# A change to a kernel

A Trainium2 kernel in raw Bass. Each change is traced through the code before it is run; then its result is given, and at the end why.

## The inputs

From the reference program:

~~~python
kernel_name = 'mk_adaln_d1_jaxref_r4_683526'
_drawn_inputs = setup_inputs
def setup_inputs(seed: int=0):
    np.random.seed(seed)
    _w = jnp.asarray
    def _L0_attn_setup():
        import jax, jax.numpy as jnp
        import numpy as np
        import math
        B, T, E = (1, 512, 256)
        H = 16
        D = E // H
        L = 64
        key = jax.random.key(seed)
        ks = jax.random.split(key, 7)
        s = lambda fan: 1.0 / math.sqrt(fan)
        return {'hidden_states': jax.random.normal(ks[0], (B, T, E), dtype=jnp.float32), 'Wq': jax.random.normal(ks[1], (E, E), dtype=jnp.float32) * s(E), 'Wk_down': jax.random.normal(ks[2], (L, E), dtype=jnp.float32) * s(E), 'Wv_down': jax.random.normal(ks[3], (L, E), dtype=jnp.float32) * s(E), 'q_to_latent': jax.random.normal(ks[4], (H, D, L), dtype=jnp.float32) * s(D), 'v_up': jax.random.normal(ks[5], (H, L, D), dtype=jnp.float32) * s(L), 'Wout': jax.random.normal(ks[6], (E, E), dtype=jnp.float32) * s(E)}
    _L0_attn_in = _L0_attn_setup()
    def _L0_ffn_setup():
        import jax, jax.numpy as jnp
        import numpy as np
        import math
        E = 16
        TOP_K = 2
        D = 256
        F = 1024
        SH = 512
        key = jax.random.key(seed)
        ks = jax.random.split(key, 10)
        s = lambda k, shape, fan: jax.random.normal(k, shape, jnp.float32) / np.sqrt(fan)
        return {'x': jax.random.normal(ks[0], (32, 64, D), jnp.float32), 'gate_w': s(ks[1], (E, D), D), 'up_w': s(ks[2], (E, F, D), D), 'up_b': s(ks[3], (E, F), D), 'gw': s(ks[4], (E, F, D), D), 'gb': s(ks[5], (E, F), D), 'down_w': s(ks[6], (E, D, F), F), 'down_b': s(ks[7], (E, D), F), 'sh_gate_w': s(ks[8], (SH, D), D), 'sh_up_w': s(ks[9], (SH, D), D), 'sh_down_w': s(jax.random.fold_in(key, 11), (D, SH), SH)}
    _L0_ffn_in = _L0_ffn_setup()
    _L0_c = _w((lambda *s: np.random.randn(*s).astype(np.float32) * 0.05)(8, 256))
    _L0_wmod = _w((lambda *s: np.random.randn(*s).astype(np.float32) * 0.05)(256, 6 * 256) * 256 ** (-0.5))
    _d = {'L0_attn_hidden_states': _L0_attn_in['hidden_states'], 'L0_attn_Wq': _L0_attn_in['Wq'], 'L0_attn_Wk_down': _L0_attn_in['Wk_down'], 'L0_attn_Wv_down': _L0_attn_in['Wv_down'], 'L0_attn_q_to_latent': _L0_attn_in['q_to_latent'], 'L0_attn_v_up': _L0_attn_in['v_up'], 'L0_attn_Wout': _L0_attn_in['Wout'], 'L0_ffn_gate_w': _L0_ffn_in['gate_w'], 'L0_ffn_up_w': _L0_ffn_in['up_w'], 'L0_ffn_up_b': _L0_ffn_in['up_b'], 'L0_ffn_gw': _L0_ffn_in['gw'], 'L0_ffn_gb': _L0_ffn_in['gb'], 'L0_ffn_down_w': _L0_ffn_in['down_w'], 'L0_ffn_down_b': _L0_ffn_in['down_b'], 'L0_ffn_sh_gate_w': _L0_ffn_in['sh_gate_w'], 'L0_ffn_sh_up_w': _L0_ffn_in['sh_up_w'], 'L0_ffn_sh_down_w': _L0_ffn_in['sh_down_w'], 'L0_c': _L0_c, 'L0_wmod': _L0_wmod}
    _x0 = _d['L0_attn_hidden_states']
    _d['L0_attn_hidden_states'] = jax.random.normal(jax.random.fold_in(jax.random.key(seed), 1), (8, 512, 256), dtype=_x0.dtype)
    del _x0
    return _d
def setup_inputs(seed=0):
    import zlib
    import numpy as np
    out = dict(_drawn_inputs(seed))
    spreads = {}
    factors = {'L0_ffn_up_b': 5.241, 'L0_ffn_gb': 5.091, 'L0_ffn_down_b': 6.25}
    for name, (base, spread) in spreads.items():
        noise = np.random.default_rng([zlib.crc32(name.encode()), seed]).standard_normal(out[name].shape)
        drawn = base * np.exp(spread * noise) if base else spread * noise
        out[name] = jnp.asarray(drawn.astype(out[name].dtype))
    for name, factor in factors.items():
        out[name] = (out[name] * factor).astype(out[name].dtype)
    return out
~~~

## The kernel

This version passes the check below. Parts that the changes do not touch are left out, as marked.

~~~python
from contextlib import ExitStack
import concourse.bass as bass
from concourse import mybir
ALU = mybir.AluOpType
ACT = mybir.ActivationFunctionType
F32 = mybir.dt.float32
F32R = mybir.dt.float32r
BF16 = mybir.dt.bfloat16
I32 = mybir.dt.int32
U32 = mybir.dt.uint32
NB = 8
T = 512
D = 256
NH = 16
DH = 16
NU = 16
NE = 16
# ... lines 18 to 22 left out
ROW = D + NE + D
SPAN = {0: (0, 512), 1: (512, 384), 3: (896, 128), 2: (1024, 256)}
MSPAN = {3: (0, 512), 2: (512, 384), 0: (896, 128), 1: (1024, 256)}
class Lane:
    def __init__(self, sem):
        self.sem, self.n, self.ops, self.seen = sem, 0, [], {}
    def wait(self, *marks):
        for m in marks:
            if m is None:
                continue
            sem, v = m
            if self.seen.get(sem.name, 0) < v:
                self.seen[sem.name] = v
                self.ops.append((None, sem, v))
    def do(self, f):
        self.n += 1
        self.ops.append((f, self.sem, 1))
        return (self.sem, self.n)
    def quiet(self, f):
        self.ops.append((f, None, 0))
    def dma(self, c, f):
        c.n += 16
        self.ops.append((f, c.sem, 16))
        return (c.sem, c.n)
    def last(self):
        return (self.sem, self.n)
# ... lines 49 to 59 left out
def block_program(nc, x, wq, wkd, wvd, q2l, vup, wo, gate, uw, ub, gw, gb, dw, db, sg, su, sd, ct, wmod,
                  cst, cpos, out):
    ctx = ExitStack()
    with ctx:
        def sem(name):
            return ctx.enter_context(nc.semaphore(name))
        def sb_in(stack, name, shape, dt=F32):
            return stack.enter_context(nc.sbuf_tensor(name, shape, dt))
        def dram(name, shape, dt=F32):
            return nc.dram_tensor(name, shape, dt).ap()
        PE, DVE, AC, PL, SP = (Lane(sem(n)) for n in ("s_pe", "s_dve", "s_act", "s_pool", "s_sp"))
        def count(name):
            return Count(sem(name))
        LB = ctx.enter_context(nc.psum_tensor("LB", [128, 1536], F32))
        MB = ctx.enter_context(nc.psum_tensor("MB", [128, 1536], F32))
        UB = ctx.enter_context(nc.psum_tensor("UB", [128, 512], F32))
        XB = ctx.enter_context(nc.psum_tensor("XB", [128, 512], F32))
        modD = dram("modD", [NB, 6, D])
        sdD = dram("sdD", [NU, 2, 128, 2, 512])
        udD = dram("udD", [NU, 2, 128, 512])
        rdD = dram("rdD", [NU, 8, 512])
        hD = dram("hD", [NB, 128, 2, 2, 512])
        xD = dram("xD", [NB, 128, 4, D])
        tab = dram("tab", [NB * T, ROW])
        tabv = tab.rearrange("(b k p) r -> b p k r", k=4, p=128)
        outv = out.rearrange("b (k p) d -> b p k d", p=128)
        out2 = out.rearrange("b t d -> (b t) d")
        xv = x.rearrange("b (k p) d -> b p k d", p=128)
        C = sb_in(ctx, "C", [128, 512])
        ident, Gm, Lm, iotaf = C[:, 0:128], C[:, 128:256], C[:, 256:384], C[:, 384:512]
        LG = sb_in(ctx, "LG", [128, 512])
        ubT = sb_in(ctx, "ubT", [128, NE, 8])
        gbT = sb_in(ctx, "gbT", [128, NE, 8])
# ... lines 93 to 118 stand in the diff
        grr = sb_in(pro, "grr", [128, 96])
        modS = sb_in(pro, "modS", [NB, 6 * D])
        modA = sb_in(pro, "modA", [NB, 2, D])
        modB = sb_in(pro, "modB", [NB, 2, D])
        WM = sb_in(pro, "WM", [128, 2, 3 * 512])
# ... lines 124 to 148 stand in the diff
        c_nm = [count(f"c_nm{i}") for i in range(2)]
        c_u = [count(f"c_u{i}") for i in range(2)]
        c_ur = [count(f"c_ur{i}") for i in range(2)]
        c_bt = [count(f"c_bt{i}") for i in range(2)]
        c_gt = count("c_gt")
        c_d8 = [count(f"c_d8{i}") for i in range(2)]
        c_rd = [count(f"c_rd{i}") for i in range(2)]
        c_h2, c_hd, c_xd = count("c_h2"), count("c_hd"), count("c_xd")
        raw = {"wq": wqr[:], "wo": wor[:]}
        kd, vd, q2, vu = (kdr[:, i, :] for i in range(4))
# ... lines 159 to 190 stand in the diff
        m = DVE.do(lambda e: e.tensor_scalar(sT, sT, 1.0, None, ALU.add))
        DVE.wait(m)
        m = DVE.do(lambda e: e.reciprocal(sT, sT))
# ... lines 194 to 259 stand in the diff
                f = (lambda e, i=i, c=c, a=a, b=b: e.matmul(ps, a(c), b(c), start=(i == 0), stop=(i == 5)))
                if i < 5:
                    PE.quiet(f)
                else:
                    m = PE.do(f)
            return m
        def stats(b, blocks, stt, mvt):
            for k in blocks:
                m = DVE.do(lambda e, k=k: e.bn_stats(stt[:, k, :], X[:, b % 4, k, :]))
            return m
        def moments(stt, mvt, rst, nmt, after, free):
            DVE.wait(after, free)
            for k in range(4):
                m = DVE.do(lambda e, k=k: e.bn_aggr(mvt[:, k, :], stt[:, k, :]))
# ... lines 274 to 280 stand in the diff
        def stats1(b):
            DVE.wait(m_xl[b], s.get("rs1"))
            s["s1", b] = stats(b, range(4), st, mv)
        def moments1(b):
            s["m1", b] = s["rs1"] = moments(st, mv, rs, nm1, s["s1", b], s.get(("xh", b - 1)))
        def scale1(b, half):
            AC.wait(s["m1", b], s.get(("hTp", b - 1)), m_xl[b])
            for k in (2 * half, 2 * half + 1):
# ... lines 289 to 325 stand in the diff
                for r, part in enumerate((0, 1, 0) if kind == 0 else (0, 0, 1)):
# ... lines 327 to 345 stand in the diff
            base = 64 * (u % 2)
            PE.wait(s["stack", u, k // 4])
            for bank, blocks in ((0, (3,)), (1, (2, 0)), (2, (1,))):
                PE.wait(mfree[bank])
                for i in blocks:
                    o, w = MSPAN[i]
                    m = PE.do(lambda e, i=i, o=o, w=w: e.matmul(MB[:, o:o + w], QS[base:base + 48, k, i * 128:(i + 1) * 128],
                                                               KS[base:base + 48, k, 0:w], start=True, stop=True))
                DVE.wait(m, s.get(("nmT", u - 1, k // 4)))
                for i in blocks:
                    o, w = MSPAN[i]
                    DVE.wait(s.get(("junk", i)))
                    mfree[bank] = s["junk", i] = DVE.do(lambda e, i=i, o=o, w=w: e.tensor_tensor_reduce(
                        junk[:, o:o + w], MB[:, o:o + w], MK[:, 512 - w:512], 1.0, -3e38, ALU.add, ALU.max,
                        NM[:, k // 4, 4 * (k % 4) + i:4 * (k % 4) + i + 1]))
            s["nm", u, k] = mfree[2]
            if k % 4 == 3:
# ... lines 363 to 374 stand in the diff
                m = SP.dma(c_nm[half], lambda e, r=r, src=src: e.dma_start(
                    QS[base + r:base + r + 1, 4 * half:4 * half + 4, :].rearrange("p h (i t) -> p (h i) t", t=128).bitcast(F32),
                    src[half][:].bitcast(F32)))
            s["nmd", u, half] = m
        def main(u, k):
            base = 64 * (u % 2)
            n = (8 * u + k)
            slot = n % NP
            PE.wait(s["stack", u, k // 4], s["nmd", u, k // 4])
            for bank, blocks in ((0, (0,)), (1, (1, 3)), (2, (2,))):
                PE.wait(lfree[bank])
                for j in blocks:
                    o, w = SPAN[j]
                    m = PE.do(lambda e, j=j, o=o, w=w: e.matmul(LB[:, o:o + w], KS[base:base + 50, k, j * 128:(j + 1) * 128],
# ... lines 389 to 391 left out
            s["main", u, k] = m
            AC.wait(m0, s.get(("pvn", n - NP)))
            lfree[0] = m1 = AC.do(lambda e: e.activation(P[slot][:, 0:512], LB[:, 0:512], ACT.Exp))
            AC.wait(m)
            m2 = AC.do(lambda e: e.activation(P[slot][:, 512:1280], LB[:, 512:1280], ACT.Exp))
            lfree[1] = lfree[2] = m2
            PL.wait(m2)
            d1 = P[slot][:, 0:1024].rearrange("p (a t) -> p a t", a=2)[:, :, 0:128]
            d2 = P[slot][:, 896:1152].rearrange("p (a t) -> p a t", a=2)
            for dd in (d1, d2):
                m = PL.do(lambda e, dd=dd: e.affine_select(out=dd, in_=dd, compare_op=ALU.is_ge, fill=0.0, base=0,
                                                          pattern=[[0, 2], [1, 128]], channel_multiplier=-1))
            s["P", n] = m
        def pv(u, g):
            b, c = u // 2, u % 2
            PE.wait(s["V", b, 0], s["V", b, 1], ufree[0])
            for h in range(4):
                PE.wait(s["P", 8 * u + 4 * g + h])
            for j in range(4):
                o, w = SPAN[j]
                for h in range(4):
                    slot = (8 * u + 4 * g + h) % NP
                    hd = 8 * c + 4 * g + h
                    m = PE.do(lambda e, j=j, o=o, w=w, h=h, slot=slot, hd=hd: e.matmul(
                        UB[32 * h:32 * h + 32, 128 * j:512], V[b % 2][:, j, hd, :], P[slot][:, o:o + w],
# ... lines 417 to 419 left out
            s["pv", u, g] = m
            AC.wait(m, s.get(("uw", u - 1, g)))
            m = ufree[0] = AC.do(lambda e: e.activation(Us[g][:], UB[:], ACT.Copy))
            SP.wait(m)
            s["uw", u, g] = SP.dma(c_u[g], lambda e: e.dma_start(udD[u, g], Us[g][:]))
        def denominators(u):
            SP.wait(s["uw", u, 0], s["uw", u, 1], s.get(("rdw", u - 2)))
            for g in range(2):
                src = udD[u, g].rearrange("(h r) (c t) -> h r c t", r=32, t=32)[:, DH, :, :]
                m = SP.dma(c_d8[u % 2], lambda e, g=g, src=src: e.dma_start(D8[u % 2][64 * g:64 * g + 64, :], src))
            s["d8", u] = m
        def inverses(u):
            DVE.wait(s["d8", u])
            m = DVE.do(lambda e: e.reciprocal(D8[u % 2][:], D8[u % 2][:]))
            SP.wait(m)
            s["rdw", u] = SP.dma(c_rd[u % 2], lambda e: e.dma_start(rdD[u].rearrange("h (c t) -> (h c) t", t=32), D8[u % 2][:]))
        def gather_heads(u):
            SP.wait(s["rdw", u], s.get(("norm", u - 2)))
            for g in range(2):
                src = udD[u, g].rearrange("(h r) t -> h r t", r=32)
                SP.dma(c_ur[u % 2], lambda e, g=g, src=src: e.dma_start(HT[u % 2][64 * g:64 * g + 64, :], src[:, 0:DH, :]))
            s["ur", u] = SP.dma(c_ur[u % 2], lambda e: e.dma_start(
                DN[u % 2][:], rdD[u].unsqueeze(1).broadcast_to([8, DH, 512])))
        def normalise(u):
            b, c = u // 2, u % 2
            PL.wait(s["ur", u], s.get(("hn", u - 1)))
            s["norm", u] = PL.do(lambda e: e.tensor_tensor(nf[:], HT[u % 2][:], DN[u % 2][:], ALU.mult))
        def split_heads(u):
            b, c = u // 2, u % 2
            m = s["norm", u]
            AC.wait(m, s.get(("out", b - 1, 1)))
# ... lines 451 to 466 stand in the diff
            m = s["x2p"] = s["x2", b, i] = PL.do(lambda e: e.tensor_tensor(xs, xs, tf[:], ALU.add))
        def stats2(b, i):
            DVE.wait(s["x2", b, i], s.get("rs2"))
            s["s2", b] = stats(b, (2 * i, 2 * i + 1), st2, mv2)
            if i == 1:
                SP.wait(s["x2", b, 0], s["x2", b, 1])
                s["xd", b] = SP.dma(c_xd, lambda e: e.dma_start(xD[b], X[:, b % 4, :, :]))
        def moments2(b):
            s["rs2"] = moments(st2, mv2, rs2, nm2, s["s2", b], s.get("th"))
        def scale2(b, half):
            AC.wait(s["rs2"], s.get(("h2", b - 1)))
            for k in (2 * half, 2 * half + 1):
                m = AC.do(lambda e, k=k: e.activation(th[:, k, :], X[:, b % 4, k, :], ACT.Identity, bias=nm2[:, k:k + 1],
                                                      scale=rs2[:, k:k + 1]))
            s["th"] = s["th", b, half] = m
        def shift2(b, half):
            ks = slice(2 * half, 2 * half + 2)
            PL.wait(s["th", b, half], s.get(("h2T", b - 1, 1)), s.get(("tabw", b - 1)), m_bt[b])
            m = PL.do(lambda e: e.tensor_tensor(th[:, ks, :], th[:, ks, :], BT[b % 2][:, 1:2, :].broadcast_to([128, 2, D]), ALU.mult))
            PL.wait(m)
            m = PL.do(lambda e: e.tensor_tensor(H2[:, ks, :], th[:, ks, :], BT[b % 2][:, 2:3, :].broadcast_to([128, 2, D]), ALU.add))
            s["h2", b] = m
            if half == 1:
                SP.wait(m)
# ... lines 491 to 546 stand in the diff
                    scale2(b - 2, 1)
                    if b + 2 < NB:
                        SP.wait(s["th", b - 2, 1])
                        load_x(b + 2, s["xd", b - 2])
                if old2 and k in (0, 2):
                    shift2(b - 2, k // 2)
            else:
# ... lines 554 to 562 stand in the diff
                    scores(b - 2)
                if old and k == 6:
                    moments2(b - 1)
                if old and k == 7:
# ... lines 567 to 572 stand in the diff
                if u + 1 < NU:
                    maxima(u + 1, k)
                if k == 4 and u < NU:
# ... lines 576 to 590 stand in the diff
            return sb_in(ctx, name, shape, dt)
        WG = [[sb(f"WG{i}{p}", [128, 2, F], F32R) for p in "hl"] for i in range(2)]
        WU = [[sb(f"WU{i}{p}", [128, 2, F], F32R) for p in "hl"] for i in range(2)]
        WD = [sb(f"WD{p}", [128, 8, D], F32R) for p in "hl"]
        WR = [sb(f"WR{i}", [128, 2048]) for i in range(2)]
        SIL = [sb(f"SIL{i}", [128, 512]) for i in range(2)]
        HF = [sb(f"HF{i}", [128, 512]) for i in range(2)]
        HTh, HTl = sb("HTh", [128, 8, 512], F32R), sb("HTl", [128, 8, 512], F32R)
        XT = [sb(f"XT{i}", [128, 2, 2, 512], F32R) for i in range(2)]
        EO = sb("EO", [128, 4, D])
        tb = [sb(f"tb{i}", [128, D]) for i in range(2)]
        DB = [sb(f"DB{i}", [128, D]) for i in range(2)]
# ... lines 603 to 608 left out
        XL = sb_in(B, "XL", [128, 4, D])
        GBt = [sb_in(B, f"GBt{i}", [128, D]) for i in range(2)]
        S = sb_in(B, "S", [128, 512])
# ... lines 612 to 619 left out
        XG = [sb(f"XG{i}", [128, 4, ROW]) for i in range(2)]
        c_wr = [count(f"c_wr{i}") for i in range(2)]
        c_xt = [count(f"c_xt{i}") for i in range(2)]
        c_xl, c_st, c_out, c_cp = count("c_xl"), count("c_st"), count("c_out"), count("c_cp")
        c_gb = [count(f"c_gb{i}") for i in range(2)]
        c_db = [count(f"c_db{i}") for i in range(2)]
        c_xg = [count(f"c_xg{i}") for i in range(2)]
        c_sc = count("c_sc")
        for lane in (PE, DVE, AC, PL, SP):
# ... lines 629 to 633 left out
        def piece(dst, src, k, n):
# ... lines 635 to 637 left out
            m = SP.dma(c_wr[i], lambda e: e.dma_start(WR[i][:, 0:k * n].rearrange("p (k n) -> p k n", k=k), src))
# ... lines 639 to 647 left out
            def cut(j):
                ks, cs = cuts[j]
                def f(free=None):
                    AC.wait(m, free)
                    mh = AC.do(lambda e: e.activation(dst[0][:, ks, cs], rv[:, ks, cs], ACT.Copy))
                    DVE.wait(m, mh, free)
                    ml = DVE.do(lambda e: e.tensor_tensor(dst[1][:, ks, cs], rv[:, ks, cs], dst[0][:, ks, cs].bitcast(F32),
                                                          ALU.subtract))
# ... lines 656 to 663 left out
        def glu(m, i, wg, wu, xt, ready, bg, bu, slot, hfree, mid):
            ps = (LB, MB)[i]
            PE.wait(ready, setfree[i][0])
            cs = slice(128 * m, 128 * m + 128)
            mg = terms3(ps[:, 0:512], lambda k: wg[0][:, k, cs], lambda k: wg[1][:, k, cs],
# ... lines 669 to 671 left out
            mu = terms3(ps[:, 512:1024], lambda k: wu[0][:, k, cs], lambda k: wu[1][:, k, cs],
                        lambda k: xt[:, 0, k, :], lambda k: xt[:, 1, k, :])
            AC.wait(mg, s.get(("hf", i)))
            ms = setfree[i][0] = AC.do(lambda e: e.activation(SIL[i][:], ps[:, 0:512], ACT.Silu, bias=bg))
            flush()
            DVE.wait(mu, ms, s.get(("ht", i)))
            mf = setfree[i][1] = s["hf", i] = DVE.do(lambda e: e.scalar_tensor_tensor(
                out=HF[i][:], in0=ps[:, 512:1024], scalar=bu, in1=SIL[i][:], op0=ALU.add, op1=ALU.mult))
            def split():
                AC.wait(mf, hfree)
                mh = AC.do(lambda e: e.activation(HTh[:, slot, :], HF[i][:], ACT.Copy))
                PL.wait(mf, mh, hfree)
# ... lines 684 to 687 left out
        def down(q, slots, last):
            ps = (LB, MB)[q % 2][:, 1024:1280]
# ... lines 690 to 707 left out
        def score_v():
            AC.wait(*ends)
# ... lines 710 to 721 left out
        def spread_v():
            DVE.wait(c["ST"])
            m = c["PT"] = DVE.do(lambda e: e.tensor_copy(PT[:], UB[:]))
            SP.wait(m)
            for k in range(4):
                dst = tab.rearrange("(b k p) r -> k p b r", k=4, p=128)[k, :, :, D:D + NE]
# ... lines 728 to 731 left out
        def bit(n):
            def v():
                if n < 29:
                    DVE.wait(c["mm"])
# ... lines 736 to 764 left out
        def tie_v():
            DVE.wait(c["mm"])
# ... lines 767 to 779 left out
        def pos_v():
# ... lines 781 to 783 left out
            DVE.wait(c["mm"])
# ... lines 785 to 793 left out
        def val_v():
            mt = c["tk"]
            DVE.wait(c["mm"])
# ... lines 797 to 816 left out
        def index(e_):
# ... lines 818 to 833 left out
            PL.wait(m, c["stored"], s.get(("eo", e_ - 2)))
# ... lines 835 to 839 left out
        def turn(e_, ck):
# ... lines 841 to 843 left out
            AC.wait(m, s.get(("glu", e_ - 2)))
            m1 = AC.do(lambda e: e.activation(XT[e_ % 2][:, 0, ck, :], XB[:], ACT.Copy))
            DVE.wait(m, m1)
# ... lines 847 to 850 left out
        for dst, src, k, n in (([w[:, :, 0:SH] for w in WG[1]], sg, 2, SH), ([w[:, :, 0:SH] for w in WU[1]], su, 2, SH),
                               ([w[:, 0:4, :] for w in WD], sd, 4, D)):
# ... lines 853 to 871 left out
        for b in range(NB):
# ... lines 873 to 895 left out
            for q in range(4):
                ps, m = down(q, [4 * (b % 2) + j for j in range(4)], None)
# ... lines 898 to 916 left out
        PL.wait(c["V4"], c["stored"], s["outb", NB - 1])
# ... lines 918 to 930 left out
        for e_ in range(NE):
# ... lines 932 to 958 left out
            PL.wait(scat[0])
            for q in range(4):
                ps, m = down(q, list(range(8)), None)
# ... lines 962 to 970 left out
                PL.wait(m)
# ... lines 972 to 982 left out
        PL.wait(scat[0])
# ... lines 984 to 999 left out
def constants():
    import numpy as np
    p = np.arange(128)
    cst = np.zeros((128, 512), np.float32)
# ... lines 1004 to 1013 left out
def kernel(**inputs):
# ... lines 1015 to 1021 left out
    cst, cpos = constants()
# ... lines 1023 to 1054 left out
~~~

## The check

Each version is built for the chip and then run in the instruction-level simulator with its race detector on. The run must end, and the outputs must be finite and agree with the reference within bounds. A version can fail by a data race, a semaphore race, a deadlock, NaN or inf, wrong values, a read of memory that it has not written, or a refusal by the build. The simulator fills memory that was never written with NaN and refuses most reads of bytes that still belong to an earlier tile. The race detector takes semaphore waits and drains, with what follows from them, as order. Queue order serves between TensorE's matmuls and transposes, except in the row-tile case below; on another engine it does not order a compute instruction's write after an earlier compute instruction's read, whatever the distance. It also counts as data races, when nothing orders them, two engines on one PSUM bank and 32-partition quadrant, reads included; two matmuls from different row tiles of one tiling mode into one bank and quadrant; and two Pool instructions in which different Q7 cores both read or both write the same 16 partitions, the cores being counted from each operand's start partition. A wait on an engine's compute instruction covers its earlier compute instructions. Most reads of SBUF or PSUM bytes last written under another tensor's name are refused, padding included.

## Change 1, to the kernel above

~~~diff
--- before.py
+++ after.py
@@ -93,26 +93,46 @@
         A = ExitStack()
         def sa(name, shape, dt=F32):
             return sb_in(A, name, shape, dt)
+        W = {"wo": (sa("woh", [128, 2, 256], F32R), sa("wol", [128, 2, 256], F32R))}
+        GPh, GPl = sa("GPh", [128, 2, 240], F32R), sa("GPl", [128, 2, 240], F32R)
+        X = sa("X", [128, 4, 4, D])
+        HT = [sa(f"HT{i}", [128, 512]) for i in range(2)]
+        DN = [sa(f"DN{i}", [128, 512]) for i in range(2)]
+        D8 = [sa(f"D8{i}", [128, 32]) for i in range(2)]
+        nf = sa("nf", [128, 512])
+        HNh = sa("HNh", [128, 2, 512], F32R)
+        HNl = sa("HNl", [128, 2, 512], F32R)
+        BT = [sa(f"BT{i}", [128, 3, D]) for i in range(2)]
+        tf = sa("tf", [128, 2, D])
+        th = sa("th", [128, 4, D])
+        H2 = sa("H2", [128, 4, D])
+        h2 = sa("h2", [128, 2, 2, 512], F32R)
+        halfc = sa("halfc", [128, 4])
+        st2 = sa("st2", [128, 4, 6])
+        mv2 = sa("mv2", [128, 4, 2])
+        rs2 = sa("rs2", [128, 4])
+        nm2 = sa("nm2", [128, 4])
+        for n in ("wq", "wk", "wv"):
+            W[n] = (sa(n + "h", [128, 2, 256], F32R), sa(n + "l", [128, 2, 256], F32R))
         MK = sa("MK", [128, 512])
-        W = {n: (sa(n + "h", [128, 2, 256], F32R), sa(n + "l", [128, 2, 256], F32R)) for n in ("wq", "wk", "wv", "wo")}
-        GPh, GPl = sa("GPh", [128, 2, 240], F32R), sa("GPl", [128, 2, 240], F32R)
         modT = sa("modT", [128, 2, 2, NB])
         QS = sa("QS", [128, 8, 512], F32R)
         KS = sa("KS", [128, 8, 512], F32R)
-        X = sa("X", [128, 4, 4, D])
         xh = sa("xh", [128, 4, D])
         st = sa("st", [128, 4, 6])
         mv = sa("mv", [128, 4, 2])
         rs = sa("rs", [128, 4])
-        halfc = sa("halfc", [128, 4])
         nm1 = sa("nm1", [128, 4])
-        nm2 = sa("nm2", [128, 4])
-        D8 = [sa(f"D8{i}", [128, 32]) for i in range(2)]
         hf = sa("hf", [128, 2, 512])
         hh = sa("hh", [128, 2, 512], F32R)
         hl = sa("hl", [128, 2, 512], F32R)
         ST = [sa(f"ST{i}", [128, 2, 512], F32R) for i in range(4)]
         V = [sa(f"V{i}", [128, 4, NH, 32]) for i in range(2)]
+        NM = sa("NM", [128, 2, 16])
+        NMh = [sa(f"NMh{i}", [16, 128], F32R) for i in range(2)]
+        NMl = [sa(f"NMl{i}", [16, 128], F32R) for i in range(2)]
+        junk = sa("junk", [128, 1280], BF16)
+        Us = [sa(f"Us{i}", [128, 512]) for i in range(2)]
         pro = ExitStack()
         wqr, wor = sb_in(pro, "wqr", [128, 512]), sb_in(pro, "wor", [128, 512])
         kdr = sb_in(pro, "kdr", [64, 4, 256])
@@ -124,25 +144,8 @@
         pro.close()
         NP = 6
         P = [sa(f"P{i}", [128, 1280]) for i in range(NP)]
-        NM = sa("NM", [128, 2, 16])
-        NMh = [sa(f"NMh{i}", [16, 128], F32R) for i in range(2)]
-        NMl = [sa(f"NMl{i}", [16, 128], F32R) for i in range(2)]
-        junk = sa("junk", [128, 1280], BF16)
-        Us = [sa(f"Us{i}", [128, 512]) for i in range(2)]
-        HT = [sa(f"HT{i}", [128, 512]) for i in range(2)]
-        DN = [sa(f"DN{i}", [128, 512]) for i in range(2)]
-        nf = sa("nf", [128, 512])
-        HNh = sa("HNh", [128, 2, 512], F32R)
-        HNl = sa("HNl", [128, 2, 512], F32R)
-        BT = [sa(f"BT{i}", [128, 3, D]) for i in range(2)]
-        tf = sa("tf", [128, 2, D])
-        th = sa("th", [128, 4, D])
-        st2 = sa("st2", [128, 4, 6])
-        mv2 = sa("mv2", [128, 4, 2])
-        rs2 = sa("rs2", [128, 4])
-        H2 = sa("H2", [128, 4, D])
-        h2 = sa("h2", [128, 2, 2, 512], F32R)
         c_in, c_mod, c_mr = count("c_in"), count("c_mod"), count("c_mr")
+        c_in0, c_in1, c_in2 = count("c_in0"), count("c_in1"), count("c_in2")
         c_x = [count(f"c_x{i}") for i in range(4)]
         c_w = [count(f"c_w{i}") for i in range(4)]
         c_q = [count(f"c_q{i}") for i in range(4)]
@@ -159,32 +162,46 @@
         gr = grr[:, 0:32]
         cT = grr[:, 32:48]
         sT = grr[:, 64:80]
-        m_c = SP.dma(c_mod, lambda e: e.dma_start(cT.rearrange("p (k b) -> p k b", k=2), ct.rearrange("(k p) b -> p k b", p=128)))
-        m_wm = SP.dma(c_mod, lambda e: e.dma_start(WM[:], wmod.rearrange("(k p) n -> p k n", p=128)))
-        SP.dma(c_in, lambda e: e.dma_start(C[:], cst))
-        m_xl = {}
+        m_xl, m_bt = {}, {}
         def load_x(b, free=None):
             SP.wait(free)
             m_xl[b] = SP.dma(c_x[b % 4], lambda e: e.dma_start(X[:, b % 4, :, :], xv[b]))
+        def load_bt(b, free=None):
+            SP.wait(free, m_modD)
+            for i, r in enumerate((2, 4, 3)):
+                m_bt[b] = SP.dma(c_bt[b % 2], lambda e, i=i, r=r: e.dma_start(
+                    BT[b % 2][:, i, :], modD[b, r:r + 1, :].broadcast_to([128, D])))
+            SP.dma(c_gt, lambda e: e.dma_start(tab[b * T:(b + 1) * T, D + NE:ROW], modD[b, 5:6, :].broadcast_to([T, D])))
+        wmv = wmod.rearrange("(k p) n -> p k n", p=128)
         load_x(0)
+        SP.dma(c_in0, lambda e: e.dma_start(cT.rearrange("p (k b) -> p k b", k=2), ct.rearrange("(k p) b -> p k b", p=128)))
+        m_wm = SP.dma(c_in0, lambda e: e.dma_start(WM[:, :, 0:512], wmv[:, :, 0:512]))
+        m_cst = SP.dma(c_in1, lambda e: e.dma_start(C[:], cst))
+        for dst, src in ((kd, wkd), (vd, wvd), (q2, q2l), (vu, vup)):
+            m_kv = SP.dma(c_in2, lambda e, dst=dst, src=src: e.dma_start(dst, src))
         for n, src in (("wq", wq), ("wo", wo)):
             SP.dma(c_in, lambda e, n=n, src=src: e.dma_start(raw[n].rearrange("p (k n) -> p k n", k=2), src.rearrange("(k p) n -> p k n", p=128)))
-        for dst, src in ((kd, wkd), (vd, wvd), (q2, q2l), (vu, vup)):
-            SP.dma(c_in, lambda e, dst=dst, src=src: e.dma_start(dst, src))
         SP.dma(c_in, lambda e: e.dma_start(gr.rearrange("p (k n) -> p k n", k=2), gate.rearrange("(k p) n -> p k n", p=128)))
         SP.dma(c_in, lambda e: e.dma_start(MK[:], cpos[:, 0:512]))
         SP.dma(c_in, lambda e: e.dma_start(ubT[:].rearrange("p e m -> p (e m)"), ub))
         m_in = SP.dma(c_in, lambda e: e.dma_start(gbT[:].rearrange("p e m -> p (e m)"), gb))
-        for b in range(1, 4):
+        load_x(1)
+        m_wm2 = SP.dma(c_mod, lambda e: e.dma_start(WM[:, :, 512:], wmv[:, :, 512:]))
+        for b in range(2, 4):
             load_x(b)
-        DVE.do(lambda e: e.memset(GPh[:].bitcast(F32), 0.0))
-        DVE.do(lambda e: e.memset(GPl[:].bitcast(F32), 0.0))
-        DVE.do(lambda e: e.memset(halfc[:], -0.5))
-        DVE.do(lambda e: e.memset(LG[:], 0.0))
+        m_half = PL.do(lambda e: e.memset(halfc[:], -0.5))
+        PL.wait(m_half)
+        m = PL.do(lambda e: e.memset(KS[32:64, :, :].bitcast(F32), 1.0))
+        PL.wait(m)
+        m_ks = PL.do(lambda e: e.memset(KS[96:128, :, :].bitcast(F32), 1.0))
+        PL.wait(m_ks)
         for i in range(2):
-            DVE.do(lambda e, i=i: e.memset(V[i][:], 1.0))
-        DVE.do(lambda e: e.memset(KS[32:64, :, :].bitcast(F32), 1.0))
-        m_ms = DVE.do(lambda e: e.memset(KS[96:128, :, :].bitcast(F32), 1.0))
+            m_vs = PL.do(lambda e, i=i: e.memset(V[i][:], 1.0))
+        PL.do(lambda e: e.memset(GPh[:].bitcast(F32), 0.0))
+        PL.do(lambda e: e.memset(GPl[:].bitcast(F32), 0.0))
+        m_gp = PL.do(lambda e: e.memset(LG[:], 0.0))
+        PL.wait(m_gp)
+        s = {}
         AC.wait(m_wm)
         m = AC.do(lambda e: e.activation(sT, cT, ACT.Exp, scale=-1.0))
         DVE.wait(m)
@@ -194,66 +211,59 @@
         DVE.wait(m)
         m_sT = DVE.do(lambda e: e.tensor_tensor(sT, sT, cT, ALU.mult))
         PE.wait(m_sT, m_wm)
-        for g in range(3):
-            for k in range(2):
-                m = PE.do(lambda e, g=g, k=k: e.matmul(LB[0:NB, g * 512:(g + 1) * 512], sT[:, 8 * k:8 * k + 8],
-                                                      WM[:, k, g * 512:(g + 1) * 512], start=(k == 0), stop=(k == 1)))
-        m_modp = m
         for c4 in range(4):
             for k in range(2):
                 m = PE.do(lambda e, c4=c4, k=k: e.matmul(UB[:, c4 * 8:c4 * 8 + 8], WM[:, k, c4 * 128:(c4 + 1) * 128],
                                                         sT[:, 8 * k:8 * k + 8], start=(k == 0), stop=(k == 1)))
-        DVE.wait(m, m_modp)
-        m = DVE.do(lambda e: e.tensor_copy(modT[:].rearrange("p a c b -> p (a c b)"), UB[:, 0:32]))
-        m_modT0 = m
-        DVE.wait(m)
-        m_modT = DVE.do(lambda e: e.tensor_scalar(modT[:, 1, :, :], modT[:, 1, :, :], 1.0, None, ALU.add))
-        m = DVE.do(lambda e: e.tensor_copy(modS[:], LB[0:NB, :]))
-        DVE.wait(m)
-        gates = modS[:].rearrange("p (a r d) -> p a r d", a=2, r=3)[:, :, 2, :]
-        m1 = DVE.do(lambda e: e.scalar_tensor_tensor(out=modA[:], in0=gates, scalar=-1.0, in1=gates, op0=ALU.mult, op1=ALU.max))
-        DVE.wait(m1)
-        DVE.do(lambda e: e.tensor_scalar(modA[:], modA[:], 0.25, None, ALU.max))
-        m2 = DVE.do(lambda e: e.tensor_scalar(modB[:], gates, 0.0, 2.0, ALU.is_ge, ALU.mult))
-        DVE.wait(m2)
-        m2 = DVE.do(lambda e: e.tensor_scalar(modB[:], modB[:], -1.0, None, ALU.add))
-        DVE.wait(m2)
-        DVE.do(lambda e: e.tensor_tensor(gates, modA[:], modB[:], ALU.mult))
-        m = DVE.do(lambda e: e.tensor_scalar(modS[:, 4 * D:5 * D], modS[:, 4 * D:5 * D], 1.0, None, ALU.add))
-        SP.wait(m)
-        m_modD = SP.dma(c_mr, lambda e: e.dma_start(modD.rearrange("b r d -> b (r d)"), modS[:]))
-        m_bt = {}
-        def load_bt(b, free=None):
-            SP.wait(free, m_modD)
-            for i, r in enumerate((2, 4, 3)):
-                m_bt[b] = SP.dma(c_bt[b % 2], lambda e, i=i, r=r: e.dma_start(
-                    BT[b % 2][:, i, :], modD[b, r:r + 1, :].broadcast_to([128, D])))
-            SP.dma(c_gt, lambda e: e.dma_start(tab[b * T:(b + 1) * T, D + NE:ROW], modD[b, 5:6, :].broadcast_to([T, D])))
-        load_bt(0)
-        load_bt(1)
-        PE.wait(m_in)
-        PE.wait(m)
+        m_modp = m
+        PE.wait(m_kv)
         for dst, (a, r) in ((0, (kd, q2)), (1, (vd, vu))):
             for c in range(2):
-                m = PE.do(lambda e, dst=dst, a=a, r=r, c=c: e.matmul(MB[:, dst * 512 + c * 256:dst * 512 + c * 256 + 256],
-                                                                    a[:, c * 128:(c + 1) * 128], r, start=True, stop=True))
-        DVE.wait(m, m_in, m_ms)
+                m_fold = PE.do(lambda e, dst=dst, a=a, r=r, c=c: e.matmul(
+                    MB[:, dst * 512 + c * 256:dst * 512 + c * 256 + 256], a[:, c * 128:(c + 1) * 128], r, start=True, stop=True))
         srcs = {"wk": MB[:, 0:512], "wv": MB[:, 512:1024], "wq": raw["wq"], "wo": raw["wo"]}
-        for n in ("wq", "wk", "wv", "wo"):
+        def split_weight(n):
+            DVE.wait(m_fold, m_in)
             h_, l_ = (W[n][i][:].rearrange("p k n -> p (k n)") for i in range(2))
-            s_ = srcs[n]
-            m = DVE.do(lambda e, h_=h_, s_=s_: e.tensor_copy(h_, s_))
-            DVE.wait(m)
-            m_w = DVE.do(lambda e, h_=h_, s_=s_, l_=l_: e.tensor_tensor(l_, s_, h_.bitcast(F32), ALU.subtract))
-        grv = gr.rearrange("p (k n) -> p k n", k=2)
-        m = DVE.do(lambda e: e.tensor_copy(GPh[:, :, 112:128], grv))
-        DVE.wait(m)
-        m_w = DVE.do(lambda e: e.tensor_tensor(GPl[:, :, 112:128], grv, GPh[:, :, 112:128].bitcast(F32), ALU.subtract))
-        xfree = [m_w]
-        ufree = [m_modT0]
-        lfree = [m, m, m]
-        mfree = [m_w, m_w, m_w]
-        s = {}
+            m = DVE.do(lambda e: e.tensor_copy(h_, srcs[n]))
+            DVE.wait(m)
+            return DVE.do(lambda e: e.tensor_tensor(l_, srcs[n], h_.bitcast(F32), ALU.subtract))
+        def column_mod():
+            DVE.wait(m_modp)
+            m = DVE.do(lambda e: e.tensor_copy(modT[:].rearrange("p a c b -> p (a c b)"), UB[:, 0:32]))
+            DVE.wait(m)
+            return m, DVE.do(lambda e: e.tensor_scalar(modT[:, 1, :, :], modT[:, 1, :, :], 1.0, None, ALU.add))
+        def split_gate():
+            grv = gr.rearrange("p (k n) -> p k n", k=2)
+            DVE.wait(m_in, m_gp)
+            m = DVE.do(lambda e: e.tensor_copy(GPh[:, :, 112:128], grv))
+            DVE.wait(m)
+            return DVE.do(lambda e: e.tensor_tensor(GPl[:, :, 112:128], grv, GPh[:, :, 112:128].bitcast(F32), ALU.subtract))
+        def row_mod():
+            PE.wait(m_wm2)
+            for g in range(3):
+                for k in range(2):
+                    m = PE.do(lambda e, g=g, k=k: e.matmul(LB[0:NB, g * 512:(g + 1) * 512], sT[:, 8 * k:8 * k + 8],
+                                                          WM[:, k, g * 512:(g + 1) * 512], start=(k == 0), stop=(k == 1)))
+            DVE.wait(m)
+            m = m_l = DVE.do(lambda e: e.tensor_copy(modS[:], LB[0:NB, :]))
+            DVE.wait(m)
+            gates = modS[:].rearrange("p (a r d) -> p a r d", a=2, r=3)[:, :, 2, :]
+            m = DVE.do(lambda e: e.scalar_tensor_tensor(out=modA[:], in0=gates, scalar=-1.0, in1=gates, op0=ALU.mult, op1=ALU.max))
+            DVE.do(lambda e: e.tensor_scalar(modB[:], gates, 0.0, 2.0, ALU.is_ge, ALU.mult))
+            DVE.wait(m)
+            DVE.do(lambda e: e.tensor_scalar(modA[:], modA[:], 0.25, None, ALU.max))
+            DVE.wait(DVE.last())
+            m = DVE.do(lambda e: e.tensor_scalar(modB[:], modB[:], -1.0, None, ALU.add))
+            DVE.wait(m)
+            DVE.do(lambda e: e.tensor_tensor(gates, modA[:], modB[:], ALU.mult))
+            m = DVE.do(lambda e: e.tensor_scalar(modS[:, 4 * D:5 * D], modS[:, 4 * D:5 * D], 1.0, None, ALU.add))
+            SP.wait(m)
+            return m_l, SP.dma(c_mr, lambda e: e.dma_start(modD.rearrange("b r d -> b (r d)"), modS[:]))
+        xfree = [None]
+        ufree = [None]
+        lfree = [None] * 3
+        mfree = [None] * 3
         def terms3(ps, lh, ll, rh, rl):
             seq = [(c, a, b) for c in range(2) for a, b in ((lh, rh), (lh, rl), (ll, rh))]
             for i, (c, a, b) in enumerate(seq):
@@ -274,7 +284,7 @@
             DVE.wait(m)
             DVE.do(lambda e: e.tensor_scalar(rst[:], mvt[:, :, 1], EPS, None, ALU.add))
             m = DVE.do(lambda e: e.tensor_scalar(nmt[:], mvt[:, :, 0], -1.0, None, ALU.mult))
-            PL.wait(m)
+            PL.wait(m, m_half)
             m = PL.do(lambda e: e.tensor_tensor(rst[:], rst[:], halfc[:], ALU.pow))
             PL.wait(m)
             return PL.do(lambda e: e.tensor_tensor(nmt[:], nmt[:], rst[:], ALU.mult))
@@ -289,37 +299,39 @@
                 m = AC.do(lambda e, k=k: e.activation(xh[:, k, :], X[:, b % 4, k, :], ACT.Identity, bias=nm1[:, k:k + 1],
                                                       scale=rs[:, k:k + 1]))
             s["xh", b] = m
-        def hT(b, c):
-            PE.wait(s["xh", b], xfree[0])
+        def hT(b, c, bk=0):
+            ps, free = ((XB, xfree), (UB, ufree))[bk]
+            PE.wait(s["xh", b], free[0], m_cst)
             for k in range(4):
-                m = PE.do(lambda e, k=k: e.transpose(XB[:, k * 128:(k + 1) * 128], xh[:, k, c * 128:(c + 1) * 128], ident))
+                m = PE.do(lambda e, k=k: e.transpose(ps[:, k * 128:(k + 1) * 128], xh[:, k, c * 128:(c + 1) * 128], ident))
             s["hTp", b] = m
             AC.wait(m, s.get(("hs", b - 1, c)), m_modT)
-            m = xfree[0] = AC.do(lambda e: e.activation(hf[:, c, :], XB[:], ACT.Identity, bias=modT[:, 0, c, b:b + 1],
+            m = free[0] = AC.do(lambda e: e.activation(hf[:, c, :], ps[:], ACT.Identity, bias=modT[:, 0, c, b:b + 1],
                                                         scale=modT[:, 1, c, b:b + 1]))
             DVE.wait(m, s.get(("proj", b - 1)))
             m = DVE.do(lambda e: e.tensor_copy(hh[:, c, :], hf[:, c, :]))
             PL.wait(m, s.get(("proj", b - 1)))
             s["hs", b, c] = PL.do(lambda e: e.tensor_tensor(hl[:, c, :], hf[:, c, :], hh[:, c, :].bitcast(F32), ALU.subtract))
-        def qk(b, c, kind):
+        def qk(b, c, kind, bk=0):
+            ps, free = ((XB, xfree), (UB, ufree))[bk]
             u = 2 * b + c
             sl = 2 * (u % 2) + kind
             wh, wl = W["wk" if kind else "wq"]
-            PE.wait(s["hs", b, 0], s["hs", b, 1], xfree[0])
-            m = terms3(XB[:], lambda k: wh[:, k, c * 128:(c + 1) * 128], lambda k: wl[:, k, c * 128:(c + 1) * 128],
+            PE.wait(s["hs", b, 0], s["hs", b, 1], free[0])
+            m = terms3(ps[:], lambda k: wh[:, k, c * 128:(c + 1) * 128], lambda k: wl[:, k, c * 128:(c + 1) * 128],
                        lambda k: hh[:, k, :], lambda k: hl[:, k, :])
             sc = 1.0 if kind else 0.125
             AC.wait(m, s.get(("stw", u - 2, kind)))
-            m1 = AC.do(lambda e: e.activation(ST[sl][:, 0, :], XB[:], ACT.Copy, scale=sc))
+            m1 = AC.do(lambda e: e.activation(ST[sl][:, 0, :], ps[:], ACT.Copy, scale=sc))
             DVE.wait(m1, m)
-            m2 = xfree[0] = DVE.do(lambda e: e.scalar_tensor_tensor(out=ST[sl][:, 1, :], in0=XB[:], scalar=sc,
+            m2 = free[0] = DVE.do(lambda e: e.scalar_tensor_tensor(out=ST[sl][:, 1, :], in0=ps[:], scalar=sc,
                                                                    in1=ST[sl][:, 0, :].bitcast(F32), op0=ALU.mult, op1=ALU.subtract))
             SP.wait(m1, m2)
             s["stw", u, kind] = SP.dma(c_w[sl], lambda e: e.dma_start(sdD[u, kind], ST[sl][:].bitcast(F32)))
             s["proj", b] = m
         def stack(u, half):
             base = 64 * (u % 2)
-            SP.wait(s["stw", u, 0], s["stw", u, 1], s.get(("main", u - 2, 4 * half + 3)), m_ms)
+            SP.wait(s["stw", u, 0], s["stw", u, 1], s.get(("main", u - 2, 4 * half + 3)), m_ks)
             hs = slice(4 * half, 4 * half + 4)
             for kind, dst in ((0, QS), (1, KS)):
                 src = sdD[u, kind].rearrange("(h d) k t -> k d h t", d=DH)
@@ -327,19 +339,20 @@
                     m = SP.dma(c_q[2 * (u % 2) + half], lambda e, r=r, part=part, dst=dst, src=src: e.dma_start(
                         dst[base + 16 * r:base + 16 * r + 16, hs, :].bitcast(F32), src[part, :, hs, :]))
             s["stack", u, half] = m
-        def vproj(b, i):
-            PE.wait(s["hs", b, 0], s["hs", b, 1], xfree[0])
+        def vproj(b, i, bk=0):
+            ps, free = ((XB, xfree), (UB, ufree))[bk]
+            PE.wait(s["hs", b, 0], s["hs", b, 1], free[0])
             wh, wl = W["wv"]
             for j in range(2):
                 t0 = (2 * i + j) * 128
-                m = terms3(XB[:, j * 256:(j + 1) * 256], lambda k, t0=t0: hh[:, k, t0:t0 + 128],
+                m = terms3(ps[:, j * 256:(j + 1) * 256], lambda k, t0=t0: hh[:, k, t0:t0 + 128],
                            lambda k, t0=t0: hl[:, k, t0:t0 + 128], lambda k: wh[:, k, :], lambda k: wl[:, k, :])
-            AC.wait(m, s.get(("pv", 2 * (b - 2) + 1, 1)), m_ms)
+            AC.wait(m, s.get(("pv", 2 * (b - 2) + 1, 1)), m_vs)
             for j in range(2):
                 k2 = 2 * i + j
                 mm = AC.do(lambda e, k2=k2, j=j: e.activation(V[b % 2][:, k2, :, 0:DH],
-                                                             XB[:, j * 256:(j + 1) * 256].rearrange("p (h d) -> p h d", d=DH), ACT.Copy))
-            xfree[0] = mm
+                                                             ps[:, j * 256:(j + 1) * 256].rearrange("p (h d) -> p h d", d=DH), ACT.Copy))
+            free[0] = mm
             s["V", b, i] = mm
             s["proj", b] = m
         def maxima(u, k):
@@ -363,12 +376,12 @@
                 s["nmall", u, k // 4] = list(mfree)
         def put_max(u, half):
             base = 64 * (u % 2)
-            PE.wait(*s["nmall", u, half], s["nm", u, 4 * half + 3], ufree[0])
-            m = s["nmT", u, half] = PE.do(lambda e: e.transpose(UB[0:16, 0:128], NM[:, half, :], ident))
+            PE.wait(*s["nmall", u, half], mfree[2])
+            m = s["nmT", u, half] = PE.do(lambda e: e.transpose(MB[0:16, 1280:1408], NM[:, half, :], ident))
             AC.wait(m, s.get(("nmd", u - 1, half)))
-            m1 = AC.do(lambda e: e.activation(NMh[half][:], UB[0:16, 0:128], ACT.Copy, scale=-1.0))
+            m1 = AC.do(lambda e: e.activation(NMh[half][:], MB[0:16, 1280:1408], ACT.Copy, scale=-1.0))
             DVE.wait(m1, m)
-            m2 = ufree[0] = DVE.do(lambda e: e.scalar_tensor_tensor(out=NMl[half][:], in0=UB[0:16, 0:128], scalar=-1.0,
+            m2 = mfree[2] = DVE.do(lambda e: e.scalar_tensor_tensor(out=NMl[half][:], in0=MB[0:16, 1280:1408], scalar=-1.0,
                                                                    in1=NMh[half][:].bitcast(F32), op0=ALU.mult, op1=ALU.subtract))
             SP.wait(m1, m2, s.get(("main", u - 2, 4 * half + 3)))
             for r, src in ((48, NMh), (49, NMl)):
@@ -451,16 +464,17 @@
             mh = AC.do(lambda e: e.activation(HNh[:, c, :], nf[:], ACT.Copy))
             PL.wait(mh, s.get(("out", b - 1, 1)))
             s["hn", u] = PL.do(lambda e: e.tensor_tensor(HNl[:, c, :], nf[:], HNh[:, c, :].bitcast(F32), ALU.subtract))
-        def outproj(b, i):
+        def outproj(b, i, bk=0):
+            ps, free = ((XB, xfree), (UB, ufree))[bk]
             wh, wl = W["wo"]
-            PE.wait(s["hn", 2 * b], s["hn", 2 * b + 1], xfree[0])
+            PE.wait(s["hn", 2 * b], s["hn", 2 * b + 1], free[0])
             for j in range(2):
                 t0 = (2 * i + j) * 128
-                m = terms3(XB[:, j * 256:(j + 1) * 256], lambda k, t0=t0: HNh[:, k, t0:t0 + 128],
+                m = terms3(ps[:, j * 256:(j + 1) * 256], lambda k, t0=t0: HNh[:, k, t0:t0 + 128],
                            lambda k, t0=t0: HNl[:, k, t0:t0 + 128], lambda k: wh[:, k, :], lambda k: wl[:, k, :])
             s["out", b, i] = m
             DVE.wait(m, m_bt[b], s.get("x2p"))
-            m = xfree[0] = DVE.do(lambda e: e.tensor_tensor(tf[:], XB[:].rearrange("p (k d) -> p k d", k=2),
+            m = free[0] = DVE.do(lambda e: e.tensor_tensor(tf[:], ps[:].rearrange("p (k d) -> p k d", k=2),
                                                             BT[b % 2][:, 0:1, :].broadcast_to([128, 2, D]), ALU.mult))
             PL.wait(m)
             xs = X[:, b % 4, 2 * i:2 * i + 2, :]
@@ -491,56 +505,77 @@
                 s["tabw", b] = SP.dma(c_h2, lambda e: e.dma_start(tabv[b][:, :, 0:D], H2[:]))
                 if b + 2 < NB:
                     load_bt(b + 2, m)
-        def h2T(b, c):
-            PE.wait(s["h2", b], xfree[0])
+        def h2T(b, c, bk=0):
+            ps, free = ((XB, xfree), (UB, ufree))[bk]
+            PE.wait(s["h2", b], free[0])
             for k in range(4):
-                m = PE.do(lambda e, k=k: e.transpose(XB[:, k * 128:(k + 1) * 128], H2[:, k, c * 128:(c + 1) * 128], ident))
+                m = PE.do(lambda e, k=k: e.transpose(ps[:, k * 128:(k + 1) * 128], H2[:, k, c * 128:(c + 1) * 128], ident))
             s["h2T", b, c] = m
             AC.wait(m, s.get(("sc", b - 1)), s.get(("hd", b - 1)))
-            m1 = AC.do(lambda e: e.activation(h2[:, 0, c, :], XB[:], ACT.Copy))
+            m1 = AC.do(lambda e: e.activation(h2[:, 0, c, :], ps[:], ACT.Copy))
             DVE.wait(m1, m)
-            m = s["h2s", b, c] = xfree[0] = DVE.do(lambda e: e.tensor_tensor(h2[:, 1, c, :], XB[:], h2[:, 0, c, :].bitcast(F32), ALU.subtract))
-        def scores(b):
-            PE.wait(s["h2s", b, 0], s["h2s", b, 1], xfree[0])
+            m = s["h2s", b, c] = free[0] = DVE.do(lambda e: e.tensor_tensor(h2[:, 1, c, :], ps[:], h2[:, 0, c, :].bitcast(F32), ALU.subtract))
+        def scores(b, bk=0):
+            ps, free = ((XB, xfree), (UB, ufree))[bk]
+            PE.wait(s["h2s", b, 0], s["h2s", b, 1], free[0])
             o = 112 - 16 * b
-            m = s["sc", b] = terms3(XB[:], lambda k: GPh[:, k, o:o + 128], lambda k: GPl[:, k, o:o + 128],
+            m = s["sc", b] = terms3(ps[:], lambda k: GPh[:, k, o:o + 128], lambda k: GPl[:, k, o:o + 128],
                                     lambda k: h2[:, 0, k, :], lambda k: h2[:, 1, k, :])
             DVE.wait(m, s.get("lg"))
-            s["lg"] = xfree[0] = DVE.do(lambda e: e.tensor_tensor(LG[:], LG[:], XB[:], ALU.add))
+            s["lg"] = free[0] = DVE.do(lambda e: e.tensor_tensor(LG[:], LG[:], ps[:], ALU.add))
             SP.wait(s["h2s", b, 1])
             s["hd", b] = SP.dma(c_hd, lambda e: e.dma_start(hD[b], h2[:].bitcast(F32)))
-        for b in range(2):
-            stats1(b)
-            moments1(b)
-            scale1(b, 0)
-            scale1(b, 1)
-            if b == 0:
-                hT(0, 0)
-                hT(0, 1)
+        stats1(0)
+        moments1(0)
+        m, m_modT = column_mod()
+        ufree[0] = m
+        scale1(0, 0)
+        scale1(0, 1)
         for c in range(2):
-            qk(0, c, 0)
-            qk(0, c, 1)
+            hT(0, c, c)
+        split_weight("wq")
+        m_qk = split_weight("wk")
+        PE.wait(m_qk)
+        for c in range(2):
+            qk(0, c, 0, 0)
+            qk(0, c, 1, 1)
             stack(c, 0)
             stack(c, 1)
-        vproj(0, 0)
-        vproj(0, 1)
-        hT(1, 0)
-        hT(1, 1)
+        m_v = split_weight("wv")
+        mfree[0] = mfree[1] = mfree[2] = m_v
+        stats1(1)
+        moments1(1)
+        scale1(1, 0)
+        scale1(1, 1)
+        PE.wait(m_v)
         for k in range(8):
             maxima(0, k)
+            if k == 0:
+                vproj(0, 0, 0)
+            if k == 1:
+                vproj(0, 1, 1)
+            if k in (2, 3):
+                hT(1, k - 2, k - 2)
             if k == 4:
                 put_max(0, 0)
+        m, m_modD = row_mod()
+        lfree[0] = lfree[1] = lfree[2] = m
+        split_weight("wo")
+        m_w = split_gate()
+        load_bt(0)
+        load_bt(1)
         AC.wait(m_w, m_modD)
+        PE.wait(m_w)
         def chores(u, k):
             b = u // 2
             new, old, old2 = b + 1 < NB, 1 <= b <= NB, 2 <= b <= NB + 1
             if u % 2 == 0:
                 if new and k < 4:
-                    qk(b + 1, k // 2, k % 2)
+                    qk(b + 1, k // 2, k % 2, int(k == 2))
                 if new and k in (4, 5):
-                    vproj(b + 1, k - 4)
+                    vproj(b + 1, k - 4, 0)
                 if old2 and k in (6, 7):
-                    h2T(b - 2, k - 6)
+                    h2T(b - 2, k - 6, int(k == 6))
                 if b + 2 < NB and k in (5, 6, 7):
                     (lambda: stats1(b + 2), lambda: moments1(b + 2), lambda: scale1(b + 2, 0))[k - 5]()
                 if old2 and k == 0:
@@ -554,9 +589,9 @@
                 if b + 2 < NB and k == 0:
                     scale1(b + 2, 1)
                 if b + 2 < NB and k in (1, 2):
-                    hT(b + 2, k - 1)
+                    hT(b + 2, k - 1, int(k == 2))
                 if old and k in (3, 4):
-                    outproj(b - 1, k - 3)
+                    outproj(b - 1, k - 3, 0)
                 if old and k in (4, 5):
                     stats2(b - 1, k - 4)
                 if old2 and k == 5:
@@ -567,6 +602,10 @@
                     scale2(b - 1, 0)
         for u in range(NU + 4):
             for k in range(8):
+                if k == 1 and u < NU:
+                    put_max(u, 1)
+                if k == 5 and u + 1 < NU:
+                    put_max(u + 1, 0)
                 chores(u, k)
                 if u < NU:
                     main(u, k)
@@ -576,15 +615,11 @@
                     pv(u, 0)
                 if k == 0 and 1 <= u <= NU:
                     pv(u - 1, 1)
-                if k == 1 and u < NU:
-                    put_max(u, 1)
-                if k == 5 and u + 1 < NU:
-                    put_max(u + 1, 0)
                 if 1 <= u <= NU and k in (1, 3, 4, 6, 7):
                     {1: denominators, 3: inverses, 4: gather_heads, 6: normalise, 7: split_heads}[k](u - 1)
                 if k in (3, 7) and 2 <= u + 2 < NU:
                     stack(u + 2, k // 4)
-        counts = [c_in, c_mod, c_mr, c_gt, c_h2, c_hd, c_xd] + c_x + c_w + c_q + c_nm + c_u + c_ur + c_bt + c_d8 + c_rd
+        counts = [c_in, c_in0, c_in1, c_in2, c_mod, c_mr, c_gt, c_h2, c_hd, c_xd] + c_x + c_w + c_q + c_nm + c_u + c_ur + c_bt + c_d8 + c_rd
         ends = [q.last() for q in (PE, DVE, AC, PL)] + [(c.sem, c.n) for c in counts]
         A.close()
         def sb(name, shape, dt=F32):
~~~

### Trace

1. The hunks, in order.
- Allocation: the order of the `sa` tensors changes. `NM`, `Us`, `HT`, `BT`, `th`, `H2` and others now precede `pro`, so only `P` follows `pro.close()`.
- New counts `c_in0`, `c_in1`, `c_in2`.
- Loads are regrouped and `WM` comes in two parts (`m_wm`, `m_wm2`). The memsets move from DVE to Pool (`m_half`, `m_ks`, `m_vs`, `m_gp`).
- The prologue becomes `split_weight`, `column_mod`, `split_gate`, `row_mod`. All `*free` lists start at None.
- `moments` waits on `m_half`.
- `hT`, `qk`, `vproj`, `outproj`, `h2T`, `scores` take `bk`, choosing `XB`/`xfree` or `UB`/`ufree`.
- `stack` waits on `m_ks`, `vproj` on `m_vs`.
- `put_max` moves from `UB` to `MB[0:16, 1280:1408]`, guarded by `mfree[2]`.
- The start-up order is rewritten, and chores pass `bk`.
- `put_max` moves to the head of each k; `counts` grows.

2. DMA counts. `c_in0` carries two DMAs and `m_wm` is 32. `c_in1` has one, `m_cst` 16. `c_in2` has four, `m_kv` 64. `c_in` has six, `m_in` 96. `c_mod` has one, `m_wm2` 16. Every wait is on the full total, so no partial count can meet it. The UB matmuls read `WM` columns 0 to 511 (c4 up to 3), covered by `PE.wait(m_sT, m_wm)`. Columns 512 to 1535 are read only after `PE.wait(m_wm2)`.

3. Pool memsets. All targets are SBUF, which is legal for Pool. The race rule concerns different Q7 cores writing the same 16 partitions, counted from each operand's start. `KS[32:64]` starts at 32 and `KS[96:128]` at 96, and each is fenced: `PL.wait(m_half)`, `PL.wait(m)`, `PL.wait(m_ks)`. The unfenced run `V[0]`, `V[1]`, `GPh`, `GPl`, `LG` all start at partition 0 with 128 partitions, so the core mapping is identical, and the tensors are distinct. `PL.wait(m_gp)` follows. `m_vs` is the `V[1]` memset and covers `V[0]`. `m_gp` covers `GPh` and `GPl` for `split_gate`, and through that DVE wait `LG` for `scores`. `m_ks` covers both `KS` halves for `stack`.

4. Aliasing. `P` (6 × 5 KiB) is allocated over `wqr`, `wor`, `kdr`, `grr`, `modS`, `modA`, `modB`, `WM`. Its first writer is the Exp in `main(0, 0)` on AC, after `AC.wait(m_w, m_modD)`. `m_w` is the last DVE op of `split_gate`, after the `wq`, `wo` and `grr` reads. DVE has waited on `m_fold` (`kdr` readers) and on the `row_mod` matmuls (`WM`, `sT` readers). `m_modD` covers the DMA read of `modS`. `ubT`/`gbT` lie outside. Peak space: the prologue tensors sum to about 30.4 KiB per partition (2+2+4+0.375+6+2+2+12), against 30 KiB for `P`. The peak rises by roughly 0.4 KiB; the total is not formed here.

5. PSUM at start-up. UB: `column_mod` waits on `m_modp` and sets `ufree[0]`; `hT(0,1,1)` waits on it. Then come `qk(0,0,1,1)`, `qk(0,1,1,1)`, `vproj(0,1,1)` and `hT(1,1,1)`, each waiting on and resetting `ufree[0]`. MB: the fold writes banks 0 and 1; `split_weight` reads them after `m_fold`; `maxima(0,0)` follows `PE.wait(m_v)`. `MK` is covered by `DVE.wait(m_fold, m_in)`. LB: `row_mod` writes first, and `lfree` takes `m_l` before `main(0,0)`. `wo` and the gate weights reach PE through `PE.wait(m_w)`.

6. `put_max` in MB. Columns 1280 to 1407 lie in bank 2 (1024 to 1535), beside `MSPAN[1]` = (1024, 256). Can PE, AC and DVE meet in that bank? The transpose waits on `mfree[2]`, the last reduce there. AC waits on `m`; DVE waits on `m1, m`; `mfree[2] = m2` then gates the next bank-2 matmul in `maxima`, and the reduce follows that matmul. At u=0, k=1, `put_max(0,1)` follows `maxima(1,0)` and waits on its `mfree[2]`; `nmall[0,1]` exists from start-up. The dropped `s["nm", u, 4*half+3]` wait was an earlier DVE mark than the current `mfree[2]`. `NM[:,1]` is next overwritten in `maxima(1,4)` after `DVE.wait(nmT[0,1])`. No overlap arises.

7. The split `s["proj", b]` mark. It is a PE mark, and a wait on it covers earlier PE instructions. `hT(1,0,0)` at k=2 waits on `proj[0]` from `vproj(0,1,1)` at k=1, which covers all readers of `hh`/`hl`. `hT(1,·)` waits on `xh[1]`, and `scale1(1,·)` waits on `hTp[0]`, the last transpose of batch 0.

8. Does the first `qk` read both halves safely? It waits on `hs[b,0]` and `hs[b,1]`, Pool marks that follow the DVE `hh` copies. `wq`/`wk` are covered by `PE.wait(m_qk)`. In the chores the UB users at k=2 and k=6 sit between `pv` at k=0 and k=4, and `pv` waits on `ufree[0]` and resets it. `pv` accumulation starts in left-out lines, so its flags are not traced.

9. `row_mod` on DVE, with instructions numbered. n0 copies `modS`, then a wait. n1 writes `modA` from `gates`. n2 writes `modB` from `gates`. `DVE.wait(m)` waits n1. n3 is `max(modA, 0.25)` in place. `DVE.wait(DVE.last())` waits n3, which covers n2. n4 updates `modB`, and the wait on n4 covers n3. n5 writes `gates` after all readers. n6 touches columns 1024 to 1279, disjoint from `gates` (512 to 767, 1280 to 1535). `SP.wait(m)` on n6 covers n5. The values match the old sequence.

10. Other same-engine neighbours. `moments1(1)` writes `rs`, `nm1` after `s["xh", 0]`; `stats1(1)` waits on `rs1`. `sT` is written in place behind waits. `load_bt` names `m_modD`, which is bound before the first call; `m_modT` is bound before `hT`. The first `stack` DMA into `KS` rows 32 to 47 follows `m_ks`.

11. Deadlock. Every wait uses a mark already returned by an earlier traced instruction, since `s[...]` lookups and local marks exist only after issue. Trace order is therefore a valid global order. Do required keys exist? `put_max(u+1,0)` at k=5 needs `nmall[u+1,0]`, set in `maxima(u+1,3)`. `main(u,4)` needs `nmd[u,1]`, set at k=1. `put_max(u,1)` needs `nmall[u,1]` from k=7 of the previous u. All are present.

12. `c_nm[half]` with the earlier issue. The next use follows `AC.wait(nmd[u-1,half])` and `SP.wait(m1, m2, …)`, so only one pair is in flight per semaphore. `QS` rows 48, 49 are written while `maxima` reads rows base to base+47, which are disjoint partitions; the `main[u-2]` wait guards earlier readers.

13. Weighing. No step found an unordered access, an unmet wait or a changed value. The riskiest new access is the transpose into MB bank 2 beside the `maxima` matmul and reduce, closed by `PE.wait(*s["nmall", u, half], mfree[2])` and `m2 = mfree[2] = DVE.do(...)`. Next are the Pool memsets, closed by `PL.wait(m_ks)` and `PL.wait(m_gp)`, and the small space growth, whose total is not formed. The forecast is a pass.

Verdict before the run: it passes the check (chance of passing: 77 in 100).

### Result

The version passed the check.

## Why change 1 passed

A near version failed with a data race:

~~~text
PsumBankConflict: PSUM bank conflict (core 0): DVE READ(MB) and the earlier PE WRITE(MB) both use PSUM bank 5, partitions 0-31, and nothing orders them: the earlier instruction is PE instruction #97 and engine DVE is only synchronized with PE instructions through #96.
Prior Instruction I-8942 :  PE Matmult out=[dt.float32@MB_set+1280:[[1536, 16], [1, 128]]] in=[dt.float32@C_set:[[512, 128], [1, 128]], dt.float32@NM_set:[[32, 128], [1, 16]]] start_tensor_calc=True stop_tensor_calc=True is_transpose=True tile_size=(128, 32) tile_position=(0, 0)  update:S[s_pe]++1
[cut]
~~~

From that version to this one:

~~~diff
--- before.py
+++ after.py
@@ -377,5 +377,5 @@
         def put_max(u, half):
             base = 64 * (u % 2)
-            PE.wait(*s["nmall", u, half], s["nm", u, 4 * half + 3])
+            PE.wait(*s["nmall", u, half], mfree[2])
             m = s["nmT", u, half] = PE.do(lambda e: e.transpose(MB[0:16, 1280:1408], NM[:, half, :], ident))
             AC.wait(m, s.get(("nmd", u - 1, half)))
~~~

The easiest place to break was `put_max`, whose transpose moved to `MB[0:16, 1280:1408]`. `MSPAN[1]` is (1024, 256), so its columns 1024 to 1279 are disjoint from 1280 to 1407, but both lie in the 512-column bank 1024 to 1535 of `MB`, and partitions 0 to 15 share the first quadrant. The check counts two engines on one bank and quadrant as a race, and the Trainium skill, "PSUM — Partial Sum Buffer", states that a different address in the same bank and quadrant still collides.

The near version waited on `s["nm", u, 4 * half + 3]`, a mark from `maxima(0, 3)` at the first call. But `put_max(0, 0)` is issued after `maxima(0, 4)`, whose `tensor_tensor_reduce` on `MB[:, 1024:1280]` waits on no PE instruction later than its own matmul. The message fits: the PE instruction I-8942 is the transpose of `NM` to `MB_set+1280`, PE #97, and DVE is synchronized only through #96. The DVE reader is cut from the message, but it is that reduce: counting the `quiet` matmuls too, the last matmul of `maxima(0, 4)` is PE #96 and the transpose of `put_max(0, 0)` is #97.

`PE.wait(*s["nmall", u, half], mfree[2])` takes the latest DVE mark on that bank, and `m2 = mfree[2]` gates the next matmul there. The original kernel needed neither, since its transpose went to `UB` behind `ufree[0]`. The near version on a chip: not run.

The trace in hindsight. Step 6 decided it: it placed columns 1280 to 1407 in the bank of `MSPAN[1]` and closed the overlap with `mfree[2]` in both directions; the near version lacks only the first, the wait of the transpose on `mfree[2]`. Step 4 did not form the space total, and step 8 left the `pv` accumulation flags untraced, since they stand in left-out lines. The pass settles that the build fits and that the values agree in the simulator. Step 6 took `nmT[0,1]` and step 11 took `nmall` partly from diff context, and both hold. The pass also settles, for the checker only, the unfenced Pool memsets of step 3.

To carry over. When a PSUM scratch output moves into spare columns of a bank that another stage uses, check that its writer waits on the latest mark of that bank at the point of issue, not only on the mark of the data it consumes, and that its last reader becomes the bank's new free mark.
